# A change to a kernel

A Trainium2 kernel in Tile. Each change is traced through the code before it is run; then its result is given, and at the end why.

## The inputs

The reference program's inputs, by name, type and shape:

~~~text
x: float32 [16, 112, 256]
ctx_1024: float32 [16, 375, 256]
L0_xattn_Wq: float32 [256, 256]
L0_xattn_bq: float32 [256]
L0_xattn_Wk: float32 [256, 256]
L0_xattn_bk: float32 [256]
L0_xattn_Wv: float32 [256, 256]
L0_xattn_bv: float32 [256]
L0_ffn_w_router: float32 [256, 8]
L0_ffn_w_gating: float32 [256, 8]
L0_ffn_w_gate: float32 [8, 256, 1024]
L0_ffn_w_up: float32 [8, 256, 1024]
L0_ffn_w_down: float32 [8, 1024, 256]
~~~

## The kernel

This version passes the check below. Lines that stand in the diff are not repeated here, as marked.

~~~python
from contextlib import ExitStack
import concourse.bass as bass
import concourse.tile as tile
from concourse import mybir
from concourse.masks import make_identity
from concourse._compat import with_exitstack
F32 = mybir.dt.float32
FR = mybir.dt.float32r
AF = mybir.ActivationFunctionType
ALU = mybir.AluOpType
ET = mybir.EngineType
AX = mybir.AxisListType
PSUM = bass.MemoryType.PSUM
X_A11, X_A12, X_A22, X_S1, X_S2, X_S3, X_S4 = range(7)
W_B11, W_B22, W_B21, W_T1, W_T2, W_T3, W_T4 = range(7)
PROD = {
    1: (X_A11, W_B11),
    2: (X_A12, W_B21),
    3: (X_S4, W_B22),
    4: (X_A22, W_T4),
    5: (X_S1, W_T1),
    6: (X_S2, W_T2),
    7: (X_S3, W_T3),
}
@with_exitstack
def kernel_body(
    ctx: ExitStack,
    tc: tile.TileContext,
    x: bass.AP,
    cx: bass.AP,
    Wq: bass.AP,
    bq: bass.AP,
    Wk: bass.AP,
    bk: bass.AP,
    Wv: bass.AP,
    bv: bass.AP,
    w_router: bass.AP,
    w_gating: bass.AP,
    w_gate: bass.AP,
    w_up: bass.AP,
    w_down: bass.AP,
    out: bass.AP,
):
    nc = tc.nc
    P = 128
    B, TQ, D = x.shape
    TK = cx.shape[1]
    E, _, FF = w_gate.shape
    KC = D // P
    NJ = FF // (2 * P)
    NT = B * TQ
    KT = 125
    NK = TK // KT
    G = 4
    GT = G * TQ
    NH = 2
    HT = NT // NH
    HB = B // NH
    N = HT // 2
    NTT = HT // P
    SCALE = 1.0 / 16.0
    EPS = 1e-5
# ... lines 63 to 78 stand in the diff
        n = 1
        for s in shape[1:]:
            n *= s
        v = t[: shape[0], :n]
# ... lines 83 to 89 stand in the diff
    make_identity(nc, ident)
    nhalf = cpool.tile([P, G], F32, name="nhalf")
# ... lines 92 to 129 stand in the diff
        nc.scalar.dma_start(wn[:, 0], Wq.rearrange("(c p) d -> p c d", p=P))
        nc.sync.dma_start(wn[:, 1], Wk.rearrange("(c p) d -> p c d", p=P))
        row(b_b[:, 0], bq)
# ... lines 133 to 144 stand in the diff
        for s in range(2):
            for j in range(KC):
                ps = psa([P, D], f"ps_w{s}{j}")
                for i in range(KC):
                    nc.tensor.transpose(
                        ps[:, i * P : (i + 1) * P], wn[:, s, i, j * P : (j + 1) * P], ident
                    )
                nc.scalar.copy(wT[:, s, j, :], ps)
    def join_weights():
        for i in range(KC):
            ps = psa([P, D], f"ps_m{i}")
            for j in range(KC):
                nc.tensor.matmul(
                    ps, wT[:, 0, j, i * P : (i + 1) * P], wT[:, 1, j, :],
                    start=(j == 0), stop=(j == KC - 1),
# ... lines 160 to 166 stand in the diff
                op0=ALU.mult, op1=ALU.add, accum_out=r_sb[:, i : i + 1],
            )
        nc.vector.tensor_tensor_reduce(
            out=junk, in0=b_b[:, 1], in1=b_b[:, 0], scale=1.0, scalar=0.0,
            op0=ALU.mult, op1=ALU.add, accum_out=bqk_b,
        )
    def join_key_bias():
        ps = psa([P, D], "ps_vb")
        for j in range(KC):
            nc.tensor.matmul(
                ps, bkb[:, j, :], wT[:, 0, j, :], start=(j == 0), stop=(j == KC - 1)
            )
        nc.vector.tensor_copy(v_b, ps)
    qkT = {}
    cs = {}
    def attn_group(g):
        xt = xg[g]
        st = spool.tile([TQ, G, nc.vector.BN_STATS_DIM], F32, tag="st4", name=f"sta{g}", bufs=2)
        mv = spool.tile([TQ, G, nc.vector.BN_AGGR_DIM], F32, tag="mv4", name=f"mva{g}", bufs=2)
# ... lines 186 to 219 stand in the diff
                    ps, m_sb[:, k, m * P : (m + 1) * P], xnT[:, k, :],
                    start=(k == 0), stop=(k == KC - 1),
                )
# ... lines 223 to 286 stand in the diff
                nc.tensor.matmul(
# ... lines 288 to 306 stand in the diff
        t0 = b * TQ
        while t0 < (b + 1) * TQ:
            tt, p0 = divmod(t0, P)
            n = min(P - p0, (b + 1) * TQ - t0)
            nc.sync.dma_start(acc[tt][p0 : p0 + n, :], x1[t0 - b * TQ : t0 - b * TQ + n, :])
            t0 += n
        st = spool.tile([TQ, nc.vector.BN_STATS_DIM], F32, tag="st1", name=f"stb{b}")
        mv = spool.tile([TQ, nc.vector.BN_AGGR_DIM], F32, tag="mv1", name=f"mvb{b}")
        nc.vector.bn_stats(st, x1)
        nc.vector.bn_aggr(mv, st)
# ... lines 317 to 375 stand in the diff
        nc.vector.reduce_sum(ps_, pr, axis=AX.X)
        nc.vector.tensor_scalar_add(ps_, ps_, 1e-9)
        nc.vector.reciprocal(ps_, ps_)
# ... lines 379 to 445 stand in the diff
        opening = t // 2 not in bk_
        if opening:
            gather(t // 2)
            bk_[t // 2] = psum(f"D{t // 2}", f"pd{h}_{e}_{t // 2}")
# ... lines 450 to 456 stand in the diff
            done.setdefault(t // 2, []).append((h, e, t, pd))
    def gather(bank, aside=False):
        if len(done.get(bank, ())) < min(2, NTT - 2 * bank):
            return
        for h, e, t, pd in done.pop(bank):
# ... lines 462 to 468 stand in the diff
                nc.vector.scalar_tensor_tensor(
                    acc[tt], pd, w, acc[tt], op0=ALU.mult, op1=ALU.add
                )
        if e == E - 1:
            t0 = (h * NTT + 2 * bank) * P
            a = accs[h, bank]
            nc.sync.dma_start(
# ... lines 476 to 485 stand in the diff
    def unwritten(d):
        n, _, _, fi, t = d[:5]
        halves = ((0,), (0, 1), (1,))[(t > 2) + (t > 3)]
        return n == newest[0] and any(f"hlo{T}{1 - fi}" in carry for T in halves)
    newest = [None]
    owed = [0]
    def fill(k, old_only=False):
        owed[0] += k
        while owed[0] and len(downs) > KEEP and not unwritten(downs[0]) and not (
            old_only and downs[0][0] == newest[0]
        ):
            down_group()
            owed[0] -= 1
# ... lines 499 to 508 stand in the diff
    def finish(*names):
        for name in names:
            if name in carry:
                carry.pop(name)()
    def parts(hid, blk):
        T, F = blk
        return [t[:, T * N : (T + 1) * N] for t in hid[F]]
    def keep_hidden(hid, blk):
        hi, lo = parts(hid, blk)
        s = sg[blk]
        nc.scalar.copy(hi, s)
        carry["hlo%d%d" % blk] = lambda: nc.vector.tensor_sub(lo, s, f(hi))
    def put_off(hid, blk, src):
        s = sg[blk]
        hi, lo = parts(hid, blk)
        carry["hf%d%d" % blk] = lambda: nc.vector.tensor_mul(s, s, src)
# ... lines 525 to 628 stand in the diff
        else:
            carry["silu01"] = lambda: silu(n, (0, 1), c12)
        if up:
            T_OF = (range(0, 3), range(4, NTT), range(3, 4))
            order = [(0, t) for t in T_OF[0]]
            order += [(1, t) for t in T_OF[1]]
            order += [(0, t) for t in T_OF[1]] + [(0, 3)]
            order += [(1, t) for t in T_OF[0]] + [(1, 3)]
            if n == len(steps) - 1:
                order.append(order.pop(order.index((0, NTT - 1))))
            seen = set()
# ... lines 640 to 679 stand in the diff
    nc.vector.tensor_copy(bkb, bk_c.unsqueeze(2).to_broadcast([P, KC, P]))
    join_biases()
    turn_weights()
    join_weights()
    go(groups[0], 2)
    batch(0, 2)
    go(groups[0], 2)
    join_key_bias()
    nc.scalar.copy(wv_hi, wv)
    nc.gpsimd.tensor_sub(wv_lo, wv, f(wv_hi))
    batch(1, 2)
    go(groups[0], 2)
    groups[1] = attn_group(1)
    go(groups[1], 3)
    batch(2, 2)
    batch(0)
# ... lines 696 to 805 stand in the diff
    "L0_ffn_w_down",
]
_OUTS = [((16, 112, 256), "float32")]
def kernel(**inputs):
    import numpy as _np
    import concourse.bacc as _bacc
    import concourse.tile as _tile
    from concourse import mybir as _mybir
    from concourse.bass_utils import run_bass_kernel_spmd as _run
    nc = _bacc.Bacc("TRN2", target_bir_lowering=False, num_devices=1)
    arrays, args = {}, []
    for name in _INS:
        a = _np.ascontiguousarray(inputs[name])
        arrays[f"in_{name}_dram"] = a
        args.append(
            nc.dram_tensor(
                f"in_{name}_dram", a.shape, _mybir.dt.from_np(a.dtype), kind="ExternalInput"
            ).ap()
        )
    for i, (shape, dtype) in enumerate(_OUTS):
        dt = _mybir.dt.from_np(_np.dtype(dtype))
        args.append(nc.dram_tensor(f"out_{i}_dram", shape, dt, kind="ExternalOutput").ap())
    with _tile.TileContext(nc) as tc:
        kernel_body(tc, *args)
    r = _run(nc, [arrays], core_ids=[0])
    got = tuple(r.results[0][f"out_{i}_dram"] for i in range(len(_OUTS)))
    return got[0]
~~~

## The check

Each version is built for the chip and then run in the instruction-level simulator with its race detector on. The run must end, and the outputs must be finite and agree with the reference within bounds. A version can fail by a data race, a semaphore race, a deadlock, NaN or inf, wrong values, a read of memory that it has not written, or a refusal by the build. The simulator fills memory that was never written with NaN and refuses most reads of bytes that still belong to an earlier tile. Tile gives a tile its slot at its first write; tiles of one tag take their slots in the order in which the code first writes them, while other ready work may be reordered; a deadlock over slots is found when the kernel is built.

## Change 1, to the kernel above

~~~diff
--- before.py
+++ after.py
@@ -63,16 +63,16 @@
     out_f = out.rearrange("b t d -> (b t) d")
     cpool = ctx.enter_context(tc.tile_pool(name="const", bufs=1))
     fpool = ctx.enter_context(tc.tile_pool(name="ffn", bufs=2))
-    apool = ctx.enter_context(tc.tile_pool(name="attn", bufs=2))
     spool = ctx.enter_context(tc.tile_pool(name="small", bufs=3))
     pspool = ctx.enter_context(tc.tile_pool(name="ps", bufs=1, space=PSUM))
+    ctx.enter_context(tc.manual_schedule(engines={ET.PE, ET.DVE, ET.Activation, ET.Pool}))
+    V, GP = nc.vector, nc.gpsimd
     PASSES = ((0, 0), (0, 1), (1, 0))
     def f(t):
         return t.bitcast(F32)
     def psum(tag, name):
         return pspool.tile([P, 512], F32, tag=tag, name=name)
-    TAGS_ALL = ["a", "A", "B", "C", "D0", "D1", "D2", "D3"]
-    tags = {"list": TAGS_ALL, "n": 0}
+    tags = {"list": ["A", "B", "C", "E", "D0", "D1", "D2", "D3"], "n": 0}
     def psa(shape, name):
         t = psum(tags["list"][tags["n"] % len(tags["list"])], name)
         tags["n"] += 1
@@ -83,7 +83,10 @@
         if len(shape) == 3:
             v = v.rearrange("p (a b) -> p a b", a=shape[1])
         return v
-    zero = fpool.tile([P, 256], F32, tag="y", name="zero", bufs=3)
+    BUFS = {"w": 8, "d": 4, "hhi": 4, "hlo": 4, "s": 11, "v1": 2, "raw": 3, "rawd": 2, "tt": 2, "y": 3}
+    def buf(tag, shape, name, dtype=F32):
+        return fpool.tile(shape, dtype, tag=tag, name=name, bufs=BUFS[tag])
+    zero = buf("y", [P, 256], "zero")
     nc.vector.memset(zero, 0.0)
     zero = zero.bitcast(mybir.dt.bfloat16)
     ident = cpool.tile([P, P], F32, name="ident")
@@ -92,38 +95,52 @@
     nc.vector.memset(nhalf, -0.5)
     warm = cpool.tile([P, G], F32, name="warm")
     nc.scalar.activation(warm, nhalf, AF.Exp)
-    xs_hi = [cpool.tile([P, N], FR, name=f"xs_hi{i}") for i in range(7)]
-    xs_lo = [cpool.tile([P, N], FR, name=f"xs_lo{i}") for i in range(7)]
-    x1T = cpool.tile([P, KC, HT], F32, name="x1T")
+    xs_hi = [[cpool.tile([P, N], FR, name=f"xs_hi{h}{i}") for i in range(7)] for h in range(NH)]
+    xs_lo = [[cpool.tile([P, N], FR, name=f"xs_lo{h}{i}") for i in range(7)] for h in range(NH)]
     pairs = [(h, b, min(2, NTT - 2 * b)) for h in range(NH) for b in range((NTT + 1) // 2)]
     accs = {(h, b): cpool.tile([P, n, D], F32, name=f"acc{h}{b}") for h, b, n in pairs}
     acc = [accs[h, b][:, i, :] for h, b, n in pairs for i in range(n)]
     cw = cpool.tile([P, NT // P, E], F32, name="cw")
-    wv_hi = cpool.tile([P, KC, D], FR, name="wv_hi")
-    wv_lo = cpool.tile([P, KC, D], FR, name="wv_lo")
-    m_sb = cpool.tile([P, KC, D], F32, name="m_sb")
     r_sb = cpool.tile([P, KC], F32, name="r_sb")
-    bv_b = cpool.tile([P, D], F32, name="bv_b")
-    v_b = cpool.tile([P, D], F32, name="v_b")
     bqk_b = cpool.tile([P, 1], F32, name="bqk_b")
     wr = cpool.tile([P, KC, 2 * E], F32, name="wr")
+    WF = 2 * 7 * P
+    wide = [buf("w", [P, WF], f"wide{i}") for i in range(7)]
+    qk_b = [wide[0][:, i * KC * GT : (i + 1) * KC * GT] for i in range(2)]
+    late = [wide[i] for i in (3, 1, 2)]
+    xg_b = [t[:TQ, : G * D] for t in late]
+    ctx_b = [t[:KT, G * D : G * D + NK * D] for t in late]
+    xnT_b = wide[4][:, : KC * GT]
+    x1_b = [wide[4][:TQ, KC * GT + i * D : KC * GT + (i + 1) * D] for i in range(3)]
+    x1T = [wide[5 + h].rearrange("p (k t) -> p k t", k=KC) for h in range(NH)]
+    wn = buf("d", [P, 2, KC, D], "wn")
+    wT = buf("d", [P, 2, KC, D], "wT")
+    wv_b = buf("d", [P, 2, KC, D], "wv_b", FR)
+    wv_hi, wv_lo = wv_b[:, 0], wv_b[:, 1]
+    mix = buf("d", [P, 4, D], "mix")
+    m_sb, bv_b, v_b = mix[:, :KC], mix[:, KC], mix[:, KC + 1]
+    b_b = buf("rawd", [P, 2, D], "b_b")
+    wv = buf("rawd", [P, KC, D], "wv")
+    bk_c = spool.tile([P, KC], F32, tag="bk_c", name="bk_c", bufs=1)
+    junk = cpool.tile([P, D], F32, name="junk")
+    bkb = buf("y", [P, D], "bkb").rearrange("p (k q) -> p k q", k=KC)
     xg = {}
     ctxs = {}
     def load_x(g):
-        t = apool.tile([TQ, G, D], F32, tag="xg", name=f"xg{g}", bufs=3)
+        t = xg_b[g % 3].rearrange("t (b d) -> t b d", b=G)
         nc.sync.dma_start(t, x[g * G : (g + 1) * G].rearrange("b t d -> t b d"))
         xg[g] = t
-    def load_ctx(b, pool=apool, tag="ctx", bufs=2):
-        t = pool.tile([KT, NK, D], F32, tag=tag, name=f"ctx{b}", bufs=bufs)
-        nc.sync.dma_start(t, cx[b].rearrange("(c p) d -> p c d", p=KT))
+    CB = 11
+    def load_ctx(b):
+        i = b % CB
+        if i < 8:
+            t = buf(("hhi", "hlo")[i % 2], [KT, NK, D], f"ctx{b}")
+        else:
+            t = ctx_b[i - 8].rearrange("p (c d) -> p c d", c=NK)
+        src = cx[b].rearrange("(p c) d -> p c d", c=NK)
+        nc.sync.dma_start(t[:TQ], src[:TQ])
+        nc.sync.dma_start(t[TQ:], src[TQ:])
         ctxs[b] = t
-    wn = fpool.tile([P, 2, KC, D], F32, tag="hhi", name="wn", bufs=4)
-    wT = fpool.tile([P, 2, KC, D], F32, tag="hlo", name="wT", bufs=4)
-    bk_c = spool.tile([P, KC], F32, tag="bk_c", name="bk_c", bufs=1)
-    b_b = fpool.tile([P, 2, D], F32, tag="dhi", name="b_b", bufs=2)
-    bkb = fpool.tile([P, D], F32, tag="y", name="bkb", bufs=3)
-    bkb = bkb.rearrange("p (k q) -> p k q", k=KC)
-    wv = fpool.tile([P, KC, D], F32, tag="rawd", name="wv", bufs=2)
     def load_weights():
         def row(t, v):
             nc.sync.dma_start(t, v.rearrange("(o d) -> o d", o=1).to_broadcast([P, D]))
@@ -133,12 +150,12 @@
         with nc.allow_non_contiguous_dma(reason="bias columns"):
             nc.sync.dma_start(bk_c, bk.rearrange("(c p) -> p c", p=P))
         row(b_b[:, 1], bk)
-        ctx_early(0)
-        ctx_early(1)
+        load_ctx(0)
+        load_ctx(1)
         row(bv_b, bv)
-        ctx_early(2)
+        load_ctx(2)
         nc.sync.dma_start(wv, Wv.rearrange("(c p) d -> p c d", p=P))
-        ctx_early(3)
+        load_ctx(3)
         nc.sync.dma_start(wr[:, :, :E], w_router.rearrange("(c p) e -> p c e", p=P))
         nc.sync.dma_start(wr[:, :, E:], w_gating.rearrange("(c p) e -> p c e", p=P))
     def turn_weights():
@@ -160,7 +177,6 @@
                 )
             nc.scalar.copy(m_sb[:, i, :], ps)
     def join_biases():
-        junk = apool.tile([P, D], F32, tag="junk", name="junkb", bufs=1)
         for i in range(KC):
             nc.vector.tensor_tensor_reduce(
                 out=junk, in0=wn[:, 1, i, :], in1=b_b[:, 0], scale=1.0, scalar=0.0,
@@ -186,34 +202,34 @@
         rs = spool.tile([TQ, G], F32, tag="rs4", name=f"rsa{g}", bufs=2)
         for i in range(G):
             if i % 2 == 0:
-                yield "rest", 1
+                yield
             nc.vector.bn_stats(st[:, i, :], xt[:, i, :])
             nc.vector.bn_aggr(mv[:, i, :], st[:, i, :])
         nc.vector.tensor_scalar_add(rs, mv[:, :, 1], EPS)
         nc.gpsimd.tensor_tensor(rs, rs, nhalf[:TQ, :G], op=ALU.pow)
-        xn = apool.tile([TQ, G, D], F32, tag="xn", name=f"xn{g}", bufs=1)
+        xn2 = [buf("tt", [TQ, 2, D], f"xn{g}_{i}") for i in range(2)]
+        xn = [xn2[i // 2][:, i % 2, :] for i in range(G)]
         for i in range(G):
             if i % 2 == 0:
-                yield "rest", 1
+                yield
             nc.vector.tensor_scalar(
-                xn[:, i, :], xt[:, i, :], mv[:, i, 0:1], rs[:, i : i + 1],
+                xn[i], xt[:, i, :], mv[:, i, 0:1], rs[:, i : i + 1],
                 op0=ALU.subtract, op1=ALU.mult,
             )
             nc.gpsimd.tensor_add(xt[:, i, :], xt[:, i, :], bv_b[:TQ])
-        xnT = apool.tile([P, KC, GT], F32, tag="xnT", name=f"xnT{g}", bufs=1)
+        xnT = xnT_b.rearrange("p (k t) -> p k t", k=KC)
         c = spool.tile([TQ, G], F32, tag="c", name=f"c{g}", bufs=2)
-        junk = apool.tile([TQ, D], F32, tag="junk", name=f"junk{g}", bufs=1)
         for k in range(KC):
-            yield "end", None
+            yield
             ps = psa([P, GT], f"ps_xT{g}_{k}")
             for i in range(G):
                 nc.tensor.transpose(
-                    ps[:, i * TQ : (i + 1) * TQ], xn[:, i, k * P : (k + 1) * P], ident[:TQ, :TQ]
+                    ps[:, i * TQ : (i + 1) * TQ], xn[i][:, k * P : (k + 1) * P], ident[:TQ, :TQ]
                 )
             nc.scalar.copy(xnT[:, k, :], ps)
-        qk = apool.tile([P, KC, GT], F32, tag="qkT", name=f"qkT{g}")
+        qk = qk_b[g % 2].rearrange("p (k t) -> p k t", k=KC)
         for m in range(KC):
-            yield "end", None
+            yield
             ps = psa([P, GT], f"ps_qk{g}_{m}")
             for k in range(KC):
                 nc.tensor.matmul(
@@ -223,64 +239,50 @@
             nc.scalar.activation(qk[:, m, :], ps, AF.Identity, bias=r_sb[:, m : m + 1])
             for i in range(2 * m, 2 * m + 2):
                 nc.vector.tensor_tensor_reduce(
-                    out=junk, in0=xn[:, i, :], in1=v_b[:TQ], scale=1.0, scalar=0.0,
+                    out=junk[:TQ], in0=xn[i], in1=v_b[:TQ], scale=1.0, scalar=0.0,
                     op0=ALU.mult, op1=ALU.add, accum_out=c[:, i : i + 1],
                 )
         nc.vector.tensor_scalar(c, c, bqk_b[:TQ], None, op0=ALU.add)
         cs[g] = c
         qkT[g] = qk
-    def attn_batch(b, spread):
+    def attn_batch(b):
         g, i = divmod(b, G)
         ct = ctxs[b]
-        if spread:
-            t = apool.tile([P, KC, TK], F32, tag="ctT", name=f"ctT{b}", bufs=1)
-            ctT = [t[:, k, :] for k in range(KC)]
-        else:
-            ctT = [tmp("s", f"ctT{b}_{k}", 11)[:, :TK] for k in range(KC)]
+        ctT = [buf("s", [P, TK], f"ctT{b}_{k}") for k in range(KC)]
         for k in range(KC):
-            yield (("end", 1), ("mid", 0))[k]
             ps = psa([P, TK], f"ps_cT{b}_{k}")
             for c in range(NK):
                 nc.tensor.transpose(
                     ps[:, c * KT : (c + 1) * KT], ct[:, c, k * P : (k + 1) * P], ident[:KT, :KT]
                 )
             nc.scalar.copy(ctT[k], ps)
-        yield "end", 0
-        while g not in qkT:
-            yield "end", 0
+            yield
         sc = psa([TQ, TK], f"ps_s{b}")
         for k in range(KC):
             nc.tensor.matmul(
                 sc, qkT[g][:, k, i * TQ : (i + 1) * TQ], ctT[k],
                 start=(k == 0), stop=(k == KC - 1),
             )
-        if spread:
-            yield "head", 1
         mx = spool.tile([TQ, 1], F32, tag="mx", name=f"mx{b}")
         nc.vector.reduce_max(mx, sc, axis=AX.X)
         cb = cs[g][:, i : i + 1]
         nc.vector.tensor_scalar(mx, mx, cb, None, op0=ALU.add)
         nb = spool.tile([TQ, 1], F32, tag="nb", name=f"nb{b}")
         nc.vector.tensor_scalar(nb, cb, mx, SCALE, op0=ALU.subtract, op1=ALU.mult)
-        yield "act", 1
-        p = apool.tile([TQ, TK], F32, tag="p", name=f"p{b}")
+        yield
+        p = buf("s", [TQ, TK], f"p{b}")
         l = spool.tile([TQ, 1], F32, tag="l", name=f"l{b}")
         nc.scalar.activation(p, sc, AF.Exp, bias=nb, scale=SCALE, accum_out=l)
-        if spread:
-            nc.scalar.activation(warm, nhalf, AF.Silu)
-        yield "end", 1
-        pT = apool.tile([KT, NK, TQ], F32, tag="pT", name=f"pT{b}")
+        yield
+        pT = buf("s", [KT, NK, TQ], f"pT{b}")
         ps = psa([KT, NK, TQ], f"ps_pT{b}")
         for c in range(NK):
             nc.tensor.transpose(ps[:, c, :], p[:, c * KT : (c + 1) * KT], ident[:TQ, :TQ])
-        if spread:
-            yield "act", 0
         nc.scalar.copy(pT, ps)
         rl = spool.tile([TQ, 1], F32, tag="rl", name=f"rl{b}")
         nc.vector.reciprocal(rl, l)
-        yield "mid", 0
-        aT_hi = apool.tile([P, KC, TQ], FR, tag="aT_hi", name=f"aTh{b}", bufs=1)
-        aT_lo = apool.tile([P, KC, TQ], FR, tag="aT_lo", name=f"aTl{b}", bufs=1)
+        yield
+        aT = buf("v1", [P, 2, KC, TQ], f"aT{b}", FR)
         ps = psa([P, KC, TQ], f"ps_aT{b}")
         for k in range(KC):
             for c in range(NK):
@@ -288,19 +290,17 @@
                     ps[:, k, :], ct[:, c, k * P : (k + 1) * P], pT[:, c, :],
                     start=(c == 0), stop=(c == NK - 1),
                 )
-        nc.scalar.copy(aT_hi, ps)
-        nc.vector.tensor_sub(aT_lo, ps, f(aT_hi))
-        yield "end", 1
+        nc.scalar.copy(aT[:, 0], ps)
+        nc.vector.tensor_sub(aT[:, 1], ps, f(aT[:, 0]))
+        yield
         po = psa([TQ, D], f"ps_o{b}")
         for k in range(KC):
             for s, (a, w) in enumerate(PASSES):
                 nc.tensor.matmul(
-                    po, (aT_hi, aT_lo)[a][:, k, :], (wv_hi, wv_lo)[w][:, k, :],
+                    po, aT[:, a, k, :], (wv_hi, wv_lo)[w][:, k, :],
                     start=(k == 0 and s == 0), stop=(k == KC - 1 and s == 2),
                 )
-        if spread or b >= HB:
-            yield "rest", 0
-        x1 = apool.tile([TQ, D], F32, tag="x1", name=f"x1_{b}", bufs=2)
+        x1 = x1_b[b % 3]
         nc.vector.scalar_tensor_tensor(
             x1, po, rl, xg[g][:, i, :], op0=ALU.mult, op1=ALU.add
         )
@@ -317,59 +317,63 @@
         rs = spool.tile([TQ, 1], F32, tag="rs1", name=f"rsb{b}")
         nc.vector.tensor_scalar_add(rs, mv[:, 1:2], EPS)
         nc.gpsimd.tensor_tensor(rs, rs, nhalf[:TQ, :1], op=ALU.pow)
-        yield "tail", 0
-        x1n = apool.tile([TQ, D], F32, tag="x1n", name=f"x1n{b}", bufs=2)
+        yield
+        x1n = buf("y", [TQ, D], f"x1n{b}")
         nc.vector.tensor_scalar(x1n, x1, mv[:, 0:1], rs, op0=ALU.subtract, op1=ALU.mult)
-        yield "mid", 1
+        yield
         ps = psa([P, KC, TQ], f"ps_x1T{b}")
         for k in range(KC):
             nc.tensor.transpose(ps[:, k, :], x1n[:, k * P : (k + 1) * P], ident[:TQ, :TQ])
-        cols = slice((b % HB) * TQ, (b % HB + 1) * TQ)
-        nc.scalar.copy(x1T[:, :, cols], ps)
-    def blocks_of_x(c0, c1):
-        return [x1T[:, k, s * N + c0 : s * N + c1] for s in range(2) for k in range(KC)]
-    def split_x(i, src, c0, c1, eng):
-        nc.scalar.copy(xs_hi[i][:, c0:c1], src)
-        eng.tensor_sub(xs_lo[i][:, c0:c1], src, f(xs_hi[i][:, c0:c1]))
-    def logits(ps, *tiles):
-        for j in tiles:
+        h, at = divmod(b, HB)
+        nc.scalar.copy(x1T[h][:, :, at * TQ : (at + 1) * TQ], ps)
+        yield
+    def blocks_of_x(h, c0, c1):
+        return [x1T[h][:, k, s * N + c0 : s * N + c1] for s in range(2) for k in range(KC)]
+    def split_x(h, i, src, c0, c1, eng):
+        nc.scalar.copy(xs_hi[h][i][:, c0:c1], src)
+        eng.tensor_sub(xs_lo[h][i][:, c0:c1], src, f(xs_hi[h][i][:, c0:c1]))
+    def sums(b, eng):
+        h = b // HB
+        c0 = (b % HB - HB // 2) * TQ
+        c1 = c0 + TQ
+        a11, a12, a21, a22 = blocks_of_x(h, c0, c1)
+        t = buf("s", [P, 4, TQ], f"sx{b}")
+        s1, s2, s3, s4 = (t[:, i, :] for i in range(4))
+        nc.vector.tensor_add(s1, a21, a22)
+        nc.vector.tensor_sub(s2, s1, a11)
+        split_x(h, X_S2, s2, c0, c1, eng)
+        nc.vector.tensor_sub(s3, a11, a21)
+        split_x(h, X_S1, s1, c0, c1, eng)
+        nc.vector.tensor_sub(s4, a12, s2)
+        split_x(h, X_S3, s3, c0, c1, eng)
+        split_x(h, X_A22, a22, c0, c1, eng)
+        split_x(h, X_S4, s4, c0, c1, eng)
+    def route(h):
+        ps = psa([P, NTT, 2 * E], f"ps_lg{h}")
+        for j in range(NTT):
             for k in range(KC):
                 nc.tensor.matmul(
-                    ps[:, j, :], x1T[:, k, j * P : (j + 1) * P], wr[:, k, :],
+                    ps[:, j, :], x1T[h][:, k, j * P : (j + 1) * P], wr[:, k, :],
                     start=(k == 0), stop=(k == KC - 1),
                 )
-    def route(h):
-        if h == 0:
-            ps = psum("D3", "ps_lg0")[:, : NTT * 2 * E].rearrange("p (j s) -> p j s", j=NTT)
-            logits(ps, *range(0, 2))
-            yield
-            logits(ps, *range(2, 3))
-            yield "act", 0
-            logits(ps, *range(3, 5))
-            yield "end", 0
-            logits(ps, *range(5, NTT))
-        else:
-            yield "mid", 1
-            ps = psa([P, NTT, 2 * E], "ps_lg1")
-            logits(ps, *range(0, 4))
-            yield "end", 1
-            logits(ps, *range(4, NTT))
+            if j == 3:
+                yield
         lg = spool.tile([P, NTT, 2, E], F32, tag="lg", name=f"lg{h}", bufs=1)
         nc.scalar.copy(lg, ps.rearrange("p j (s e) -> p j s e", s=2))
-        yield "rest", 1
         mx = spool.tile([P, NTT, 2], F32, tag="lmx", name=f"lmx{h}", bufs=1)
         nc.vector.reduce_max(mx, lg, axis=AX.X)
         nc.vector.tensor_sub(lg, lg, mx.unsqueeze(3).to_broadcast([P, NTT, 2, E]))
-        yield "act", 1
+        yield
         nc.scalar.activation(lg[:, :, 0, :], lg[:, :, 0, :], AF.Exp)
         nc.scalar.activation(lg[:, :, 1, :], lg[:, :, 1, :], AF.Exp, scale=10.0)
-        nc.scalar.activation(warm, nhalf, AF.Silu)
-        yield "rest", 1
+        if h == NH - 1:
+            nc.scalar.activation(warm, nhalf, AF.Silu)
+        yield
         sm = spool.tile([P, NTT, 2], F32, tag="lsm", name=f"lsm{h}", bufs=1)
         nc.vector.reduce_sum(sm, lg, axis=AX.X)
         nc.vector.reciprocal(sm, sm)
         nc.vector.tensor_mul(lg, lg, sm.unsqueeze(3).to_broadcast([P, NTT, 2, E]))
-        yield "rest", 1
+        yield
         pr = spool.tile([P, NTT, E], F32, tag="lpr", name=f"lpr{h}", bufs=1)
         nc.vector.tensor_mul(pr, lg[:, :, 0, :], lg[:, :, 1, :])
         ps_ = spool.tile([P, NTT], F32, tag="lps", name=f"lps{h}", bufs=1)
@@ -379,67 +383,84 @@
         nc.vector.tensor_mul(
             cw[:, h * NTT : (h + 1) * NTT, :], pr, ps_.unsqueeze(2).to_broadcast([P, NTT, E])
         )
-    steps = [(h, e, j, m) for h in range(NH) for e in range(E) for j in range(NJ) for m in range(2)]
+        yield
+    steps = [(e, h, j, m) for e in range(E) for h in range(NH) for j in range(NJ) for m in range(2)]
+    PER = 2 * NJ
+    NW = E * PER
     wts = {}
     wds = {}
     raws = {}
-    def load_raw(n):
-        if n >= len(steps) or n in raws:
-            return
-        h, e, j, m = steps[n]
-        src = (w_gate, w_up)[m]
+    rawds = {}
+    tts = {}
+    def load_raw(k):
+        e, i = divmod(k, PER)
+        j, m = divmod(i, 2)
         fs = slice(2 * j * P, (2 * j + 2) * P)
-        raw = fpool.tile([P, 4, P], F32, tag="raw", name=f"raw{n}", bufs=4)
+        raw = buf("raw", [P, 4, P], f"raw{k}")
         nc.sync.dma_start(
             raw.rearrange("p (k s) f -> p k (s f)", k=KC),
-            src[e, :, fs].rearrange("(k p) f -> p k f", p=P),
+            (w_gate, w_up)[m][e, :, fs].rearrange("(k p) f -> p k f", p=P),
         )
-        rd = None
-        if m == 1:
-            rd = fpool.tile([P, 2, D], F32, tag="rawd", name=f"rawd{n}", bufs=2)
-            nc.sync.dma_start(rd, w_down[e, fs, :].rearrange("(s p) d -> p s d", p=P))
-        raws[n] = (raw, rd)
-    def load_t(n):
-        if n >= len(steps):
-            return
-        load_raw(n)
-        raw = raws[n][0]
-        b12, b11, b22, b21 = (raw[:, i, :] for i in range(4))
-        tt = fpool.tile([P, 4, P], F32, tag="tt", name=f"tt{n}", bufs=2)
+        raws[k] = raw
+    def load_rawd(q):
+        e, j = divmod(q, NJ)
+        fs = slice(2 * j * P, (2 * j + 2) * P)
+        rawds[q] = buf("rawd", [P, 2, D], f"rawd{q}")
+        nc.sync.dma_start(rawds[q], w_down[e, fs, :].rearrange("(s p) d -> p s d", p=P))
+    def load_t(k):
+        b12, b11, b22, b21 = (raws[k][:, i, :] for i in range(4))
+        tt = buf("tt", [P, 4, P], f"tt{k}")
         t1, t2, t3, t4 = (tt[:, i, :] for i in range(4))
         nc.gpsimd.tensor_sub(t1, b12, b11)
         nc.gpsimd.tensor_sub(t3, b22, b12)
         nc.gpsimd.tensor_sub(t2, b22, t1)
         nc.gpsimd.tensor_sub(t4, b21, t2)
-        hi = fpool.tile([P, 7, P], FR, tag="whi", name=f"whi{n}", bufs=3)
-        lo = fpool.tile([P, 7, P], FR, tag="wlo", name=f"wlo{n}", bufs=3)
-        wts[n] = (hi, lo)
-        tts[n] = tt
-    def wparts(n):
-        return ((slice(0, 3), raws[n][0][:, 1:4]), (slice(3, 7), tts[n]))
-    def load_hi(n, part):
-        if n < len(steps):
-            d, w = wparts(n)[part]
-            nc.scalar.copy(wts[n][0][:, d], w)
-    def load_lo(n):
-        if n < len(steps) and n not in ready:
-            ready.add(n)
-            for d, w in wparts(n):
-                nc.gpsimd.tensor_sub(wts[n][1][:, d], w, f(wts[n][0][:, d]))
-    ready = set()
-    tts = {}
-    def load_d(n):
-        rd = raws[n][1]
-        dhi = fpool.tile([P, 2, D], FR, tag="dhi", name=f"dhi{n}", bufs=2)
-        dlo = fpool.tile([P, 2, D], FR, tag="dlo", name=f"dlo{n}", bufs=2)
-        nc.scalar.copy(dhi, rd)
-        nc.gpsimd.tensor_sub(dlo, rd, f(dhi))
-        wds[n] = (dhi, dlo)
+        tts[k] = tt
+    def wparts(k):
+        return ((slice(0, 3), raws[k][:, 1:4]), (slice(3, 7), tts[k]))
+    def load_hi(k, part):
+        if k not in wts:
+            t = buf("w", [P, 2, 7, P], f"w{k}", FR)
+            wts[k] = (t[:, 0], t[:, 1])
+        d, w = wparts(k)[part]
+        nc.scalar.copy(wts[k][0][:, d], w)
+    def load_lo(k):
+        for d, w in wparts(k):
+            nc.gpsimd.tensor_sub(wts[k][1][:, d], w, f(wts[k][0][:, d]))
+    def load_d(q):
+        t = buf("d", [P, 2, 2, D], f"wd{q}", FR)
+        nc.scalar.copy(t[:, 0], rawds[q])
+        nc.gpsimd.tensor_sub(t[:, 1], rawds[q], f(t[:, 0]))
+        wds[q] = (t[:, 0], t[:, 1])
+    todo = {}
+    def plan(n, what, k):
+        todo.setdefault((n, what), []).append(k)
+    for k in range(NW):
+        e, i = divmod(k, PER)
+        if e == 0:
+            n = i - 2
+            plan(n - 1, "raw", k)
+        else:
+            n = 2 * PER * (e - 1) + PER + (2, 4, 6, 7, 8, 10, 12, 13)[i]
+            plan(n - 2, "raw", k)
+        plan(n if e == 0 else n - 1, "t", k)
+        plan(n, "hi", k)
+        plan(n + 1, "lo", k)
+    for q in range(E * NJ):
+        e, j = divmod(q, NJ)
+        n = 2 * j + 1 if e == 0 else 2 * PER * (e - 1) + PER + 2 * j + 7
+        plan(n - 3, "rawd", q)
+        plan(n, "d", q)
+    def due(n, what, *more):
+        for k in todo.pop((n, what), ()):
+            {"raw": load_raw, "rawd": load_rawd, "t": load_t, "lo": load_lo, "d": load_d,
+             "hi": load_hi}[what](k, *more)
     downs = []
     banks = {}
     done = {}
     def down_group():
-        n, h, e, fi, t, hs, first, last = downs.pop(0)
+        n, h, q, fi, t, hs, first, last = downs.pop(0)
+        e = q // NJ
         if (h, e) not in banks:
             banks[(h, e)] = {}
         bk_ = banks[(h, e)]
@@ -450,7 +471,7 @@
         pd = bk_[t // 2][:, (t % 2) * D : (t % 2 + 1) * D]
         for s, (a, w) in enumerate(PASSES):
             nc.tensor.matmul(
-                pd, hs[a][:, t * P : (t + 1) * P], wds[n][w][:, fi, :],
+                pd, hs[a][:, t * P : (t + 1) * P], wds[q][w][:, fi, :],
                 start=(opening and s == 0), stop=(last and s == 2), skip_group_check=True,
             )
         if last:
@@ -462,7 +483,7 @@
             tt = h * NTT + t
             w = cw[:, tt, e : e + 1]
             if aside:
-                y = fpool.tile([P, D], F32, tag="y", name=f"y{h}_{e}_{t}", bufs=3)
+                y = buf("y", [P, D], f"y{h}_{e}_{t}")
                 nc.scalar.activation(y, pd, AF.Copy, scale=w)
                 nc.gpsimd.tensor_add(acc[tt], acc[tt], y)
             else:
@@ -476,10 +497,12 @@
                 out_f[t0 : t0 + a.shape[1] * P, :].rearrange("(t p) d -> p t d", p=P), a
             )
     def prod(n, ps, i, start, stop):
+        e, h, j, m = steps[n]
+        w_ = wts[e * PER + 2 * j + m]
         xi, wi = PROD[i]
         for s, (w, a) in enumerate(PASSES):
             nc.tensor.matmul(
-                ps, wts[n][w][:, wi, :], (xs_hi, xs_lo)[a][xi],
+                ps, w_[w][:, wi, :], (xs_hi, xs_lo)[a][h][xi],
                 start=(start and s == 0), stop=(stop and s == 2), skip_group_check=True,
             )
     KEEP = 6
@@ -499,10 +522,10 @@
         if len(downs) <= KEEP:
             owed[0] = 0
     sg = {}
-    def tmp(tag, n, bufs=1):
-        return fpool.tile([P, N], F32, tag=tag, name=f"{tag}_{n}", bufs=bufs)
+    def tmp(tag, n):
+        return buf(tag, [P, N], f"{tag}_{n}")
     def silu(n, blk, src):
-        s = tmp("s", f"{n}s", 11) if blk == (0, 0) else src
+        s = tmp("s", f"{n}s") if blk == (0, 0) else src
         nc.scalar.activation(s, src, AF.Silu)
         sg[blk] = s
     carry = {}
@@ -525,104 +548,92 @@
         carry["hhi%d%d" % blk] = lambda: nc.scalar.copy(hi, s)
         carry["hlo%d%d" % blk] = lambda: nc.vector.tensor_sub(lo, s, f(hi))
     waiting = []
-    def offer(place, kind):
-        for it in waiting:
-            if it[1][0] == place and it[1][1] in (kind, None):
-                it[1] = next(it[0], None)
-                if it[1] is None:
-                    waiting.remove(it)
-                return
-    def background(gen):
-        waiting.append([gen, next(gen)])
-    def step(n, new_x=None):
-        h, e, j, m = steps[n]
+    def offer(n=1):
+        while n and waiting:
+            try:
+                next(waiting[0])
+                n -= 1
+            except StopIteration:
+                waiting.pop(0)
+    def step(n):
+        e, h, j, m = steps[n]
         up = m == 1
-        load_raw(n + 3)
-        load_t(n + 2)
-        load_lo(n + 1)
+        for what in ("raw", "rawd", "t", "lo"):
+            due(n, what)
+        hi_now = list(todo.get((n, "hi"), ()))
+        todo.pop((n, "hi"), None)
+        def hi(part):
+            for k in hi_now:
+                load_hi(k, part)
         if up:
             hid = [
                 (
-                    fpool.tile([P, HT], FR, tag="hhi", name=f"hhi{n}_{F}", bufs=4),
-                    fpool.tile([P, HT], FR, tag="hlo", name=f"hlo{n}_{F}", bufs=4),
+                    buf("hhi", [P, HT], f"hhi{n}_{F}", FR),
+                    buf("hlo", [P, HT], f"hlo{n}_{F}", FR),
                 )
                 for F in range(2)
             ]
-        def renew(*blocks):
-            if new_x:
-                for k in blocks:
-                    new_x(k)
-        pa, pb, pc = (psum(t, f"p{t}{n}")[:, :N] for t in "ABC")
-        finish("hf10", "hf01", "lo_S3")
+        pa, pb, pc, pe = (psum(t, f"p{t}{n}")[:, :N] for t in "ABCE")
+        finish("hf10", "hf01")
         if up:
             finish("hlo11")
             gather(1)
-        offer("head", m)
+        offer()
         prod(n, pa, 1, True, False)
-        v1 = tmp("v1", n, 2)
+        v1 = tmp("v1", n)
         nc.scalar.copy(v1, pa)
         finish("silu01", "hhi10", "hhi01")
-        offer("act", m)
-        renew("A11")
-        prod(n, pb, 6, True, False)
-        w16 = tmp("s", f"{n}w", 11)
+        offer()
+        prod(n, pb, 6, True, True)
+        w16 = tmp("s", f"{n}w")
         nc.vector.tensor_add(w16, v1, pb)
         if up:
             finish("hlo10")
             newest[0] = n
-            finish("lo_A11")
         else:
             finish("hlo00", "hlo01")
             gather(2, True)
-        load_hi(n + 2, 0)
-        renew("S2")
+        hi(0)
         prod(n, pc, 5, True, False)
         fill(1, not up)
         prod(n, pa, 2, False, True)
         if up:
             nc.vector.tensor_mul(sg[(0, 0)], sg[(0, 0)], pa)
-            load_hi(n + 2, 1)
-            load_d(n)
-            renew("S1")
+            hi(1)
+            due(n, "d")
         else:
             silu(n, (0, 0), pa)
             gather(3, True)
-            load_hi(n + 2, 1)
-        prod(n, pb, 7, False, False)
-        u3 = tmp("s", f"{n}u", 11)
-        nc.vector.tensor_add(u3, v1, pb)
-        c22 = u3
+            hi(1)
+        prod(n, pe, 7, True, True)
+        u3 = tmp("s", f"{n}u")
+        nc.vector.tensor_add(u3, w16, pe)
+        c22 = tmp("s", f"{n}c22")
         nc.vector.tensor_add(c22, u3, pc)
-        crowded = any(it[1] == ("rest", 0) for it in waiting)
-        offer("rest", m)
+        offer()
         fill(2)
-        offer("mid", m)
+        offer()
         fill(1)
         if up:
             keep_hidden(hid, (0, 0))
-            renew("A12")
         else:
-            gather(0, crowded)
+            gather(0)
             silu(n, (1, 1), c22)
-        prod(n, pb, 4, False, True)
-        c21 = tmp("s", f"{n}c", 11)
-        nc.vector.tensor_add(c21, v1, pb)
+        prod(n, pb, 4, True, True)
+        c21 = u3
+        nc.vector.tensor_add(c21, u3, pb)
         if up:
             nc.vector.tensor_mul(sg[(1, 1)], sg[(1, 1)], c22)
             keep_hidden(hid, (1, 1))
-            finish("lo_S1")
-            offer("tail", m)
-            renew("S3", "A22")
         else:
             silu(n, (1, 0), c21)
-            offer("tail", m)
+        offer()
         fill(2)
         prod(n, pc, 3, False, True)
         c12 = w16
         nc.vector.tensor_add(c12, w16, pc)
         fill(1)
-        offer("end", m)
-        renew("S4")
+        offer()
         if up:
             for blk, src in (((1, 0), c21), ((0, 1), c12)):
                 put_off(hid, blk, src)
@@ -640,40 +651,44 @@
             for F, t in order:
                 last = j == NJ - 1 and t in seen
                 seen.add(t)
-                downs.append((n, h, e, 1 - F, t, hid[F], j == 0, last))
-    ctx.enter_context(tc.manual_schedule(engines={ET.PE, ET.DVE, ET.Activation, ET.Pool}))
-    V, GP = nc.vector, nc.gpsimd
+                downs.append((n, h, e * NJ + j, 1 - F, t, hid[F], j == 0, last))
     WARM = 8
-    idle = psum("a", "idle")
+    idle = psum("A", "idle")
     def go(gen, n=1):
         for _ in range(n):
             next(gen, None)
-    def ctx_early(b):
-        load_ctx(b, fpool, ("hhi", "hlo")[b % 2], 4)
-    FIRST = HB + 2
-    start = [max(0, 2 * b - 2) for b in range(FIRST)]
+    start = [max(0, 2 * b - 2) for b in range(B)]
+    LAST = start[B - 1] + 8
     load_x(0)
     load_weights()
     load_x(1)
-    ctx_early(4)
+    load_ctx(4)
     load_x(2)
+    for b in range(5, CB):
+        load_ctx(b)
     groups = {0: attn_group(0)}
     batches = {}
-    at = [0] * FIRST
+    at = [0] * B
     def batch(b, n=1):
         if at[b] == 0:
-            batches[b] = attn_batch(b, False)
-            next(batches[b])
+            batches[b] = attn_batch(b)
         go(batches[b], n)
         at[b] += n
     def tick(t, order=(3, 4, 2, 5, 6, 0, 1, 8, 7)):
         for s in order:
-            for b in range(FIRST):
-                if t - start[b] == s == at[b] and not (b >= HB and s == 8):
+            for b in range(B):
+                if t - start[b] == s == at[b]:
                     batch(b)
-        for b in range(5, FIRST):
-            if t == start[b] - 4:
-                ctx_early(b)
+        for b in range(CB, B):
+            if t == start[b - CB] + 6:
+                load_ctx(b)
+        for b in range(B):
+            if b % HB >= HB // 2 and t == start[b] + 8:
+                sums(b, GP)
+            if b % HB == HB // 2 - 1 and t == start[b] + 9:
+                h = b // HB
+                for i in range(2):
+                    split_x(h, (X_A11, X_A12)[i], blocks_of_x(h, 0, N)[i], 0, N, GP)
     for _ in range(WARM):
         nc.tensor.matmul(idle, zero[:, :P], zero, start=True, stop=True)
     go(groups[0], 3)
@@ -696,110 +711,62 @@
     batch(1)
     batch(3, 2)
     batch(2)
-    a_sum = []
-    for tag in ("whi", "wlo"):
-        t = fpool.tile([P, 2, N], F32, tag=tag, name=f"sx{tag}", bufs=3)
-        a_sum += [t[:, 0, :], t[:, 1, :]]
-    def sums(b, eng):
-        c0 = (b - HB // 2) * TQ
-        c1 = c0 + TQ
-        a11, a12, a21, a22 = blocks_of_x(c0, c1)
-        s1, s2, s3, s4 = (t[:, c0:c1] for t in a_sum)
-        nc.vector.tensor_add(s1, a21, a22)
-        nc.vector.tensor_sub(s2, s1, a11)
-        split_x(X_S2, s2, c0, c1, eng)
-        nc.vector.tensor_sub(s3, a11, a21)
-        split_x(X_S1, s1, c0, c1, eng)
-        nc.vector.tensor_sub(s4, a12, s2)
-        split_x(X_S3, s3, c0, c1, eng)
-        split_x(X_A22, a22, c0, c1, eng)
-        split_x(X_S4, s4, c0, c1, eng)
-    last = start[HB - 1] + 8
-    tags["list"] = [t for t in TAGS_ALL if t != "D3"]
-    router = route(0)
-    for t in range(3, last - 1):
-        if t == last - 2:
-            go(router)
-        tick(t, (6, 4, 2, 0, 8) if t == last - 2 else (3, 4, 2, 5, 6, 0, 1, 8, 7))
+    T_STEP = LAST - 4
+    routers = [route(h) for h in range(NH)]
+    for t in range(3, T_STEP):
+        tick(t)
         go(groups[1], {3: 2, 5: 1, 6: 1, 7: 2}.get(t, 0))
-        if t == 8:
-            groups[2] = attn_group(2)
-        if 8 <= t <= 15:
-            go(groups[2], 2 if t == 8 else 1)
-        if t in (6, 8):
-            load_t(t // 2 - 3)
-        if t in (9, 11):
-            load_hi(t // 2 - 4, 0)
-            load_hi(t // 2 - 4, 1)
-        if t == 10:
-            load_lo(0)
+        for g in (2, 3):
+            if t == 8 * g - 8:
+                groups[g] = attn_group(g)
+            if 8 * g - 8 <= t <= 8 * g - 1:
+                go(groups[g], 2 if t == 8 * g - 8 else 1)
         if t == 11:
             load_x(3)
-        if t in (12, 14):
-            i = t // 2 - 6
-            split_x((X_A11, X_A12)[i], blocks_of_x(0, N)[i], 0, N, GP)
-        if t in (last - 5, last - 3):
-            sums(HB - 4 + (t - last + 5) // 2, GP)
-    tick(last - 1, (3,))
-    sums(HB - 2, GP)
-    tick(last - 1, (7,))
-    tick(last - 1, (5, 4, 6))
-    go(router)
-    tick(last, (8,))
-    sums(HB - 1, V)
-    tick(last)
-    tags["list"] = ["D2"]
-    def second_half():
-        yield "mid", 0
-        yield from batches[HB + 1]
-        for b in range(FIRST, B):
-            if b + 1 < B:
-                load_ctx(b + 1)
-            yield from attn_batch(b, True)
-        yield from route(1)
-        yield from sums_later()
-    def sums_later():
-        a11, a12, a21, a22 = blocks_of_x(0, N)
-        for i in range(2):
-            t = apool.tile([P, KC, GT], F32, tag="qkT", name=f"sx{i}b")
-            a_sum[2 * i], a_sum[2 * i + 1] = t[:, 0, :], t[:, 1, :]
-        s1, s2, s3, s4 = a_sum
-        for o, u, v, op in (
-            (s1, a21, a22, ALU.add), (s2, s1, a11, ALU.subtract),
-            (s3, a11, a21, ALU.subtract), (s4, a12, s2, ALU.subtract),
-        ):
-            if o is not s2 and o is not s4:
-                yield "rest", 1
-            nc.gpsimd.tensor_tensor(o, u, v, op=op)
-    def new_x(name):
-        a11, a12, a21, a22 = blocks_of_x(0, N)
-        s1, s2, s3, s4 = a_sum
-        i, src = {
-            "A11": (X_A11, a11), "A12": (X_A12, a12), "A22": (X_A22, a22), "S1": (X_S1, s1),
-            "S2": (X_S2, s2), "S3": (X_S3, s3), "S4": (X_S4, s4),
-        }[name]
-        nc.scalar.copy(xs_hi[i], src)
-        if name in ("A11", "S1", "S3"):
-            carry["lo_" + name] = lambda: V.tensor_sub(xs_lo[i], src, f(xs_hi[i]))
-        else:
-            GP.tensor_sub(xs_lo[i], src, f(xs_hi[i]))
-    load_ctx(FIRST)
-    per_half = len(steps) // NH
+        if start[HB - 1] + 9 <= t:
+            go(routers[0])
+        if t == 12:
+            due(-3, "raw")
+            due(-2, "raw")
+            due(-2, "rawd")
+        if t in (25, 27):
+            due((t - 25) // 2 - 2, "t")
+        if t == 28:
+            due(-1, "raw")
+        if t == 29:
+            for part in range(2):
+                load_hi(0, part)
+            todo.pop((-2, "hi"))
+        if t == 31:
+            due(-1, "lo")
+    def rest():
+        for t in range(T_STEP, LAST + 1):
+            for s in (3, 4, 2, 5, 6, 0, 1, 8, 7):
+                for b in range(B):
+                    if t - start[b] == s == at[b]:
+                        batch(b)
+                        yield
+            for b in (B - 2, B - 1):
+                if t == start[b] + 8:
+                    sums(b, GP)
+                    yield
+        yield from routers[1]
+    tags["list"] = ["D0", "D1", "D2", "D3"]
+    waiting.append(rest())
+    for part in range(2):
+        load_hi(1, part)
+    todo.pop((-1, "hi"))
     for n in range(len(steps)):
-        if n == 0:
-            waiting += [[router, ("act", 0)], [batches[HB], ("rest", 0)]]
-            background(second_half())
-            background(attn_group(3))
+        step(n)
         if n == 1:
-            tags["list"] = ["a"]
-        assert not (waiting and n == per_half - 1)
-        step(n, new_x if n == per_half - 1 else None)
+            offer(99)
     KEEP = 0
     finish("hlo00", "hf10", "hlo11", "hhi10", "hf01", "hhi01", "hlo10", "hlo01")
     while downs:
         down_group()
         for bank in range(4):
             gather(bank)
+    assert not todo, todo
 _INS = [
     "x", "ctx_1024", "L0_xattn_Wq", "L0_xattn_bq", "L0_xattn_Wk", "L0_xattn_bk", "L0_xattn_Wv",
     "L0_xattn_bv", "L0_ffn_w_router", "L0_ffn_w_gating", "L0_ffn_w_gate", "L0_ffn_w_up",
~~~

### Trace

1. Hunks in diff order.
 - Pools: `attn` goes, `manual_schedule` moves to the top, and PSUM tag `a` is replaced by `E`.
 - `BUFS`/`buf`: fixed slot counts for the `fpool` tags.
 - Constants: `xs_hi`/`xs_lo` become one set per half; seven `wide` tiles of tag `w` carry x, ctx, qk, xnT, x1 and x1T; `wn`, `wT`, `wv_b`, `mix` take tag `d`.
 - `load_ctx`: two DMAs, row order `(p c)`, ring of `CB = 11`.
 - `attn_group`/`attn_batch`: new buffers, plain yields.
 - `sums`, `split_x`, `route`: indexed by half.
 - Weights: steps ordered e, h, j, m; `plan`/`due`; weights shared by both halves.
 - `step`: fourth product bank `pe`; `u3 = w16 + pe`; `c21 = u3 + pb`; plain `offer`.
 - Driver: all 16 batches run by ticks, the last ones through `rest()`.

2. Sizes. `_OUTS` gives B=16, TQ=112, D=256, so HB=8, HT=896, N=448, NTT=7. The eight-entry tuple indexed by i gives PER=8 and NJ=4. A scores tile fits one bank and `ctx_b` must end inside 1792 columns, so NK is at most 3; three chunks of 125 fit everywhere.

3. Does SBUF fit? `ffn` bytes per partition: w 57344, d 16384, hhi and hlo 28672, s 19712, v1 3584, raw 6144, rawd 4096, tt 4096, y 3072: 143104. Const, with E taken as 8: 576 for ident, nhalf and warm, xs 50176, acc 14336, cw 448, r_sb and bqk_b 64, wr 128, junk 1024: 66752. `small` comes to about 1920 padded. The total is 211776. The Trainium skill puts usable SBUF at about 208 KiB, 212992 bytes. It fits by about 1,200 bytes; a smaller E helps. PSUM has eight tags for eight banks.

4. `(p c)` permutes the keys. `ctT` columns and the `ct[:, c]` value chunks use the same permutation, so softmax times values is unchanged.

5. Does a batch read `qkT[g]` before it exists? `yield` after `nc.scalar.copy(ctT[k], ps)` sits inside the k loop, so stages are s=0,1 transposes, 2 scores, 3 exp, 4 pT, 5 aT, 6 x1, 7 x1n, 8 x1T. Batch 12 has start 22 and scores at t=24. Group 3 takes two nexts at t=16 and one each to t=23, nine in all, which sets `qkT[3]`. This closes. Batches 0 to 3 enter the loop with `at` = 3, 3, 3, 2, and stages 3, 3, 3, 2 follow at t=3, 3, 5, 6.

6. Ring reuse. `load_ctx(11)` runs at t=6, after batch 0's last `ct` read at s=5. `load_x(3)` at t=11 rewrites `late[0]`, whose x was last read by batch 3 at t=10. `qk_b[0]` is rewritten at t=14 and 15, after batch 3's scores at t=6. These close.

7. Tag `w`, eight slots, seven wide. w0 takes the eighth. Before w1, `wide[1]` has its last access by batch 9 at t=21, `wide[2]` by batch 11 at t=26, and `wide[5]` in `route(0)` soon after t=21. So w1, w2 (step 0) and w3 (step 1) have slots, and `offer(99)` after step 1 frees the rest before w4. For expert 1, k=8 is first written at step 10, after w0's last use at step 8; k=15 is written at step 21 and used at 23.

8. Tags `raw`, `tt`, `rawd`. At step n raw k=n+3 is written while n+1 and n+2 live: three slots. `tt` holds n+1 and n+2: two slots. `rawd` 2 is loaded at step 2, after `load_d(0)` at step 1. The keys due at -3, -2, -1 are all consumed in the driver, so the final assert holds; `d` keys for e=0 are 1, 3, 5, 7 and for later experts odd, matching the `up` branch.

9. Tag `s`, 11 slots: a gate/up pair holds at most seven live, and `rest()` adds at most p, pT or one `sx`. Tag `v1`: aT14 is finished by step 0's second offer, before aT15 is written at the fourth. For `ps_lg0` in rotation, six further `psa` calls fall between its two parts, under eight. No slot cycle appears.

10. New products: `pb` now holds product 6 alone, `pe` product 7 alone, then `pb` product 4. `w16 = v1+P6`, `u3 = w16+P7`, `c22 = u3+P5`, `c21 = u3+P4`. The old code accumulated 6, 7 and 4 in `pb`, so the sums agree. Restarting `pb` follows the read into `w16`, which Tile tracks.

11. Who writes `xs_hi[1]` and `xs_lo[1]`? A11 and A12 come from `tick` when `b % HB == 3` and `t == start[b] + 9`: b=11, start 20, t=29, inside `range(3, T_STEP)`. The other five come from `sums(b, ...)`, 112 columns per batch, for b=12..15. With `start = max(0, 2 * b - 2)`, the starts are 22, 24, 26, 28 and the due ticks 30, 32, 34, 36.

12. `LAST = start[B - 1] + 8` is 36 and `T_STEP = LAST - 4` is 32. `for t in range(3, T_STEP): tick(t)` ends at t=31, so `tick` performs `sums(12)` at 30 and nothing later. Does `rest()` cover 32, 34 and 36? It loops t=32..36, but its test is `for b in (B - 2, B - 1): if t == start[b] + 8`, that is b=14 at 34 and b=15 at 36. At t=32 it runs batch 13's s=8, which writes x1T, but no `sums(13)`.

13. Is b=13 reached elsewhere? `sums` has two callers, `tick` and `rest`. `split_x` for A11/A12 does not touch the five. So with c0 = (13 % 8 - 4)*112 = 112, columns 112..223 of `xs_hi[1]` and `xs_lo[1]` for S1..S4 and A22 are never written. Half 0 is complete: b=4..7 at t=14, 16, 18, 20.

14. First read: step 8 is e=0, h=1. `prod(n, pa, 1, ...)` and product 2 use A11 and A12, which are whole. `prod(n, pb, 6, True, True)` reads `xs_hi[1][X_S2]` over all 448 columns, including the unwritten 112. These are separate const-pool tiles with one slot each, so no earlier tile owned the bytes, and the simulator's fill there is NaN. The product would feed `pb`, then `w16`, `c12` and the outputs of half 1. The tiles do have slots, since `sums(12)` wrote other columns, so allocation does not stop the build.

15. Everything traced before step 8 closes, and the omission of `sums(13)` is certain on every schedule. The forecast is that NaN shows itself first, in the products of half 1; a report worded as an uninitialised read is the nearest alternative.

Verdict before the run: it produces NaN or inf (chance of passing: 3 in 100).

### Result

The version deadlocked.

~~~text
DeadlockException: Deadlock detected!
Tile rawd6_2828 (needed by I-2829, InstDMACopy from kernel.py::409) is waiting for a slot of tag 'rawd' of pool 'ffn' (bufs=2); all of that tag's slots are held by rawd4_2521, rawd5_2670.
Tile raw13_2826 (needed by I-2827, InstDMACopy from kernel.py::400) is waiting for a slot of tag 'raw' of pool 'ffn' (bufs=3); all of that tag's slots are held by raw10_2519, raw11_2592, raw12_2668.
Tile tt12_2746 (needed by I-2747, InstTensorTensor from kernel.py::414) is waiting for a slot of tag 'tt' of pool 'ffn' (bufs=2); all of that tag's slots are held by tt10_2594, tt11_2672.
If the tiles on a line above must be live at the same time, raise bufs= for their tag or give some of them another tag.
  line 795, in kernel: with _tile.TileContext(nc) as tc:
~~~

## Trying a fix

`tt12` needs one of two `tt` slots, held by `tt10` and `tt11`. The table puts `t` of k=10, 11, 12 at steps 13, 14, 15 and `lo` at 15, 16, 17. Step 15 walks `("raw", "rawd", "t", "lo")`, so on Pool, in written order under `manual_schedule`, `load_t(12)` waits for `tt10`, whose last reader, `load_lo(10)`, stands behind it. `raw13` and `rawd6` belong to step 16 and are stuck behind the same Pool queue. Step 8 counted only expert 0's spacing. A repair must put `lo` before `t`; a third slot takes 2048 bytes, and step 3 leaves about 1,200. The build stopped before the unwritten columns of steps 12 to 14 could show: `rest` also needs `sums(13)` at t=32.

~~~diff
--- before.py
+++ after.py
@@ -559,5 +559,5 @@
         e, h, j, m = steps[n]
         up = m == 1
-        for what in ("raw", "rawd", "t", "lo"):
+        for what in ("raw", "rawd", "lo", "t"):
             due(n, what)
         hi_now = list(todo.get((n, "hi"), ()))
@@ -747,5 +747,5 @@
                         batch(b)
                         yield
-            for b in (B - 2, B - 1):
+            for b in range(B - 3, B):
                 if t == start[b] + 8:
                     sums(b, GP)
~~~

At step 15 `load_lo(10)` now frees `tt10` before `load_t(12)`; its high part was copied in step 14, so no new wait turns back. At most three `raw` and two `rawd` tiles stay live in the later schedule. `sums(13)` follows batch 13's last stage and fills the missing columns, adding one short `s` tile and one yield; `aT15` then moves to step 0's fifth offer, still after `aT14` is done. A further fault hidden beyond step 15 is the main risk. Chance of passing: 86 in 100.

The patched version passed the check.

The run confirms that the patched version builds and passes; it was not run on a chip. It cures the slot cycle and keeps the change, giving up only that `load_t` may precede `load_lo` on Pool. Neither hunk was tested alone, so the need for `sums(13)` rests on the code. "A repair must put `lo` before `t`" is too strong: planning later experts' "t" at n would also leave two live.

## Why change 1 failed

The check text's slot rule decides: a first write waits for a free slot, and under `manual_schedule` a release written later on the same engine, if that engine is listed in `engines=`, cannot overtake it. The passing kernel also put `load_t(n + 2)` before `load_lo(n + 1)`, but its cadence of one tile per step kept two live. For the second fault, the check refuses a read of memory that the version has not written: every column that a product reads needs a writer.

On a chip. The build stops while the instructions are being ordered, so no program exists and nothing reaches a chip.

The trace in hindsight. Step 8 went wrong: "`tt` holds n+1 and n+2: two slots" was counted from expert 0, where t is due at k-2 and lo at k-1. The branch for later experts was not run for `tt`, though step 7 used its n values. Step 8's `raw` count likewise covered expert 0; three slots do suffice for expert 1 once the lo reads can run. Step 9's "No slot cycle appears" was too wide. Step 15's "closes" speaks only of what comes before step 8 and is not refuted, since the cycle lies in kernel step 15.

Steps 11 to 14 found a real gap in the code, and the patched version closes it with `range(B - 3, B)`. No run showed its effect: the build stopped first. The forecast in step 15 failed because a deadlock found at the build precedes any read.

To carry over. When a change replaces a one-tile-per-step prefetch with an uneven table, tabulate first write and last read for each branch of the table against the tag's slots. In a step where a tile is both freed and claimed, check which comes first on the engine that does both.
